# A change to a kernel

A Trainium2 kernel in Tile for eight cores. Each change is traced through the code before it is run; then its result is given, and at the end why.

## The inputs

From the reference program:

~~~python
kernel_name = 'mk_early_fusion_d1_tok_img1024_r4_e53ca8'
~~~

The reference program's inputs, by name, type and shape, before any split over the cores:

~~~text
x: bfloat16 [16, 3, 96, 96]
txt: bfloat16 [16, 32, 256]
L0_tok_cls_token: bfloat16 [1, 1, 256]
L0_tok_cls_pos_embedding: bfloat16 [1, 1, 256]
L0_tok_ln1_g: bfloat16 [768]
L0_tok_ln1_b: bfloat16 [768]
L0_tok_W: bfloat16 [768, 256]
L0_tok_bias: bfloat16 [256]
L0_tok_ln2_g: bfloat16 [256]
L0_tok_ln2_b: bfloat16 [256]
L0_attn_wq: bfloat16 [256, 256]
L0_attn_wk: bfloat16 [256, 256]
L0_attn_wv: bfloat16 [256, 256]
L0_attn_wo: bfloat16 [256, 256]
L0_ffn_gate_w: bfloat16 [8, 256]
L0_ffn_beta: bfloat16 [8]
L0_ffn_gate_proj_w: bfloat16 [8, 256, 512]
L0_ffn_up_proj_w: bfloat16 [8, 256, 512]
L0_ffn_down_proj_w: bfloat16 [8, 512, 256]
L0_ffn_shared_gate_w: bfloat16 [1, 256, 512]
L0_ffn_shared_up_w: bfloat16 [1, 256, 512]
L0_ffn_shared_down_w: bfloat16 [1, 512, 256]
~~~

## The kernel

This version passes the check below.

~~~python
import numpy as np
import concourse.bass as bass
import concourse.tile as tile
from concourse import mybir
from concourse.kernels.custom_comms.operand import DstId, remote_transfer
from concourse.libnrt import PhysicalAddress, get_dma_mask_from_physical, logical_to_physical_core_id
ACT = mybir.ActivationFunctionType
ALU = mybir.AluOpType
AX = mybir.AxisListType
BF = mybir.dt.bfloat16
F32 = mybir.dt.float32
FH = mybir.dt.float16
T = 69
NP = 36
EPS = 1e-5
def input_shard_spec():
    eight = ("core_a", "core_b", "hbm")
    return {"x": (eight, None, None, None), "txt": (eight, None, None)}
def _tables():
    bf = mybir.dt.np(BF)
    def pack(items, rows):
        cols, parts, pos = {}, [], 0
        for name, arr in items:
            full = np.zeros((rows, arr.shape[1]), np.float32)
            full[: arr.shape[0]] = arr
            cols[name] = (pos, arr.shape[1])
            parts.append(full)
            pos += arr.shape[1]
        return np.concatenate(parts, 1), cols
    eye = np.eye(128, dtype=np.float32)
    rot = np.zeros((128, 128), np.float32)
    for i in range(0, 128, 2):
        rot[i + 1, i] = -1.0
        rot[i, i + 1] = 1.0
    m8 = np.zeros((128, 8), np.float32)
    for h in range(8):
        m8[16 * h : 16 * h + 16, h] = 1
    rep = np.zeros((16, 2, 3, 112), np.float32)
    for s_ in range(2):
        for c in range(3):
            for p in range(16):
                rep[p, s_, c, 64 * s_ + 16 * c + p] = 1
    ca, cola = pack([("M8", m8), ("IR", np.concatenate([eye, rot], 1))], 128)
    selh = np.zeros((2, 77, T), np.float32)
    for b in range(2):
        selh[b, 68, 0:NP] = 1
        selh[b, 64, NP] = selh[b, 65, NP] = 1
        for i in range(32):
            selh[b, 32 * b + i, 37 + i] = 1
    selg = np.zeros((77, 100), np.float32)
    selg[67] = 1
    selb = np.zeros((77, 100), np.float32)
    selb[66] = 1
    selt = np.zeros((77, 8), np.float32)
    for i in range(8):
        selt[69 + i, i] = 1
    seqpos = np.concatenate([np.arange(1, 37), [0], np.arange(37, 69)])
    mq = np.where(seqpos[None, :] > seqpos[:, None], -1e30, 0.0).astype(np.float32)
    mk = np.ascontiguousarray(mq.T)
    omega = 1.0 / 10000.0 ** (np.arange(64, dtype=np.float64) / 63)
    y, x = np.meshgrid(np.arange(6), np.arange(6), indexing="ij")
    y = y.reshape(-1)[:, None] * omega[None]
    x = x.reshape(-1)[:, None] * omega[None]
    pe = np.concatenate([np.sin(x), np.cos(x), np.sin(y), np.cos(y)], 1).astype(np.float32)
    pet = np.zeros((T, 256), np.float32)
    pet[:NP] = pe
    cb, colb = pack(
        [("SELH0", selh[0]), ("SELH1", selh[1]), ("SELG", selg), ("SELB", selb), ("SELT", selt), ("MQ", mq), ("MK", mk)], 77)
    freqs = 1.0 / 10000.0 ** (np.arange(0, 16, 2, dtype=np.float64) / 16)
    ang = seqpos[:, None] * freqs[None, :]
    cos = np.repeat(np.cos(ang), 2, axis=1).T
    sin = np.repeat(np.sin(ang), 2, axis=1).T
    cs = np.stack([np.tile(cos, (8, 1)), np.tile(sin, (8, 1))], 1)
    cs = np.concatenate([cs.reshape(128, -1), eye[:, :T]], 1)
    return rep.reshape(16, -1).astype(bf), ca.astype(bf), cola, cb.astype(bf), colb, cs.astype(np.float32), pet
def _to_rank0(arm, buf, src, sem):
    rank = arm.logical % 8
    node = arm.node_id_4 & 1
    first = (arm.logical - rank) % 128
    here = logical_to_physical_core_id(first + rank, node, trn_type="TRN2")
    there = logical_to_physical_core_id(first, node, trn_type="TRN2")
    pa = PhysicalAddress.from_phys(there)
    return remote_transfer(
        dst_ids=[DstId(rid=pa.rid, pnc=pa.pnc)],
        dma_engine_mask=get_dma_mask_from_physical(here, there),
        remote_sem=sem,
        src=src,
        dst=buf[:, rank],
    )
def _arrivals(arm):
    node = arm.node_id_4 & 1
    phys = [logical_to_physical_core_id(i, node, trn_type="TRN2") for i in range(8)]
    return sum(get_dma_mask_from_physical(p, phys[0]).bit_count() for p in phys[1:])
def kernel(tc, ins, outs):
    nc = tc.nc
    rep, ca, cola, cb_, colb, cs, pet = _tables()
    rdram = nc.inline_tensor(rep, name="ktab_r")
    adram = nc.inline_tensor(ca, name="ktab_a")
    bdram = nc.inline_tensor(cb_, name="ktab_b")
    fdram = nc.inline_tensor(cs, name="ktab_f")
    pdram = nc.inline_tensor(pet, name="ktab_p")
    mm = nc.tensor.matmul
    V_, A_, G_ = nc.vector, nc.scalar, nc.gpsimd
    def bc(ap, shape):
        return ap.broadcast_to(shape)
    with tc.sbuf_pool(name="sb", bufs=1) as sb:
        def S(shape, name, dt=BF):
            return sb.tile(shape, dt, name=name)
        X = S([112, 2, 36, 16], "X")
        Wt = S([112, 8, 256], "Wt")
        gb1 = S([16, 2, 48], "gb1")
        R = S([16, 2, 3, 112], "R")
        A = S([128, ca.shape[1]], "A")
        B = S([77, cb_.shape[1]], "B")
        CSt = S([128, 3, T], "CSt", F32)
        tt = S([77, 256], "tt")
        betab = S([T, 8], "betab")
        dum = S([128, 512], "dum")
        ones = S([128, 1], "ones")
        V_.memset(X[32:64], 0.0)
        V_.memset(dum[:], 0.0)
        V_.memset(ones[:], 1.0)
        V_.memset(Wt[32:64], 0.0)
        pe0 = S([T, 256], "pe0", F32)
        def load_x(eng, b, c):
            eng.dma_start(
                out=X[16 * c : 16 * c + 16, b].rearrange("p (g w) j -> p g (w j)", w=6),
                in_=ins["x"][b, c].rearrange("(h p) w -> p h w", p=16),
            )
        Wsrc = ins["L0_tok_W"][:, :].rearrange("(p s q c) d -> s c p q d", p=16, s=2, q=8, c=3)
        def load_w(eng, s, c):
            eng.dma_start(out=Wt[64 * s + 16 * c : 64 * s + 16 * c + 16], in_=Wsrc[s, c])
        nc.gpsimd.dma_start(out=gb1[:, 0], in_=ins["L0_tok_ln1_g"][:].rearrange("(p f) -> p f", p=16))
        nc.gpsimd.dma_start(out=gb1[:, 1], in_=ins["L0_tok_ln1_b"][:].rearrange("(p f) -> p f", p=16))
        nc.gpsimd.dma_start(out=R[:].rearrange("p s c d -> p (s c d)"), in_=rdram[:, :])
        load_x(nc.gpsimd, 0, 2)
        load_x(nc.gpsimd, 1, 2)
        load_x(nc.sync, 0, 0)
        load_x(nc.scalar, 0, 1)
        load_x(nc.sync, 1, 0)
        load_x(nc.scalar, 1, 1)
        load_w(nc.sync, 0, 0)
        load_w(nc.scalar, 0, 1)
        load_w(nc.sync, 1, 0)
        load_w(nc.scalar, 1, 1)
        load_w(nc.sync, 0, 2)
        load_w(nc.scalar, 1, 2)
        nc.scalar.dma_start(out=B[:], in_=bdram[:, :])
        nc.scalar.preload_act_table_set("natural_log_exp_and_others")
        nc.gpsimd.dma_start(out=A[:], in_=adram[:, :])
        nc.gpsimd.dma_start(out=tt[66:67], in_=ins["L0_tok_bias"][:].unsqueeze(0))
        nc.gpsimd.dma_start(out=tt[67:68], in_=ins["L0_tok_ln2_g"][:].unsqueeze(0))
        nc.gpsimd.dma_start(out=tt[68:69], in_=ins["L0_tok_ln2_b"][:].unsqueeze(0))
        nc.gpsimd.dma_start(out=tt[65:66], in_=ins["L0_tok_cls_pos_embedding"][0])
        nc.gpsimd.dma_start(out=tt[64:65], in_=ins["L0_tok_cls_token"][0])
        nc.sync.dma_start(out=tt[0:64], in_=ins["txt"][:, :, :].rearrange("b t d -> (b t) d"))
        nc.sync.dma_start(out=pe0[:], in_=pdram[:, :])
        wraw = {}
        for n in "kqvo":
            wraw[n] = S([128, 2, 256], "wraw_" + n)
            nc.sync.dma_start(out=wraw[n][:], in_=ins["L0_attn_w" + n][:, :].rearrange("(o p) i -> p o i", p=128))
        nc.gpsimd.dma_start(out=CSt[:].rearrange("p a t -> p (a t)"), in_=fdram[:, :])
        nc.gpsimd.dma_start(out=tt[69:77], in_=ins["L0_ffn_gate_w"][:, :])
        nc.gpsimd.dma_start(out=betab[:], in_=ins["L0_ffn_beta"][:].partition_broadcast(T))
        wg, wu, wd = [], [], []
        for e in range(9):
            if e == 0:
                gsrc, usrc, dsrc = (ins["L0_ffn_shared_%s_w" % n][0] for n in ("gate", "up", "down"))
            else:
                gsrc, usrc, dsrc = (ins["L0_ffn_%s_proj_w" % n][e - 1] for n in ("gate", "up", "down"))
            g = S([128, 2, 512], "wg%d" % e)
            u = S([128, 2, 512], "wu%d" % e)
            d = S([128, 4, 256], "wd%d" % e)
            nc.sync.dma_start(out=g[:], in_=gsrc.rearrange("(k p) m -> p k m", p=128))
            nc.sync.dma_start(out=u[:], in_=usrc.rearrange("(k p) m -> p k m", p=128))
            nc.sync.dma_start(out=d[:], in_=dsrc.rearrange("(m p) h -> p m h", p=128))
            wg.append(g)
            wu.append(u)
            wd.append(d)
        def ka(name, rows=128):
            p, n = cola[name]
            return A[0:rows, p : p + n]
        def kb(name, rows=77):
            p, n = colb[name]
            return B[0:rows, p : p + n]
        I128 = ka("IR")[:, 0:128]
        IR = ka("IR")
        I69 = ka("IR", T)[:, 0:T]
        I69F = CSt[0:T, 2]
        epsc = S([128, 1], "epsc", F32)
        V_.memset(epsc[:], EPS)
        mhalf = S([T, 1], "mhalf", F32)
        V_.memset(mhalf[:], -0.5)
        onef = S([1, 1], "onef", F32)
        V_.memset(onef[:], 1.0)
        V = [S([T, 16, 17], "V%d" % b, FH) for b in range(2)]
        every = [S([T, 8, 256], "every%d" % b) for b in range(2)]
        GX = S([112, 2, 36, 8], "GX")
        GL = S([112, 2, 36, 8], "GL")
        X2 = S([112, 2, 36, 8], "X2")
        I128F = S([128, 128], "I128F", F32)
        t2T = S([128, 2, 128], "t2T", F32)
        varT = S([128, 128], "varT", F32)
        V_.memset(t2T[:], 0.0)
        V_.memset(varT[:], 1.0)
        M8 = S([128, 8, T], "M8", FH)
        for b in range(2):
            G_.memset(V[b][:], 1.0)
            G_.memset(every[b][:], 0.0)
        with tc.psum_pool(name="pa", bufs=1) as ps:
            def P1(shape, name):
                return ps.tile(shape, F32, name=name, tag="one", bufs=7)
            man = tc.manual_schedule(engines={mybir.EngineType.PE, mybir.EngineType.DVE, mybir.EngineType.Activation})
            man.__enter__()
            def rstd_of(out, var, eps, power=-0.5):
                A_.activation(out, var, ACT.Ln, bias=eps)
                A_.activation(out, out, ACT.Exp, scale=power)
            def dummy(n):
                for i in range(n):
                    mm(dps[:, 0:256], lhsT=dum[:, 0:128], rhs=dum[:, 0:256], start=True, stop=True)
            dps = ps.tile([128, 512], F32, name="dps", tag="acc", bufs=1)
            dummy(16)
            gbp = P1([112, 2, 8], "gbp")
            gbv = gb1[:].rearrange("p i (s q c) -> p i s q c", s=2, c=3)
            for s_ in range(2):
                for c in range(3):
                    mm(gbp[:], lhsT=R[:, s_, c], rhs=gbv[:, :, s_, :, c], start=(s_ + c == 0), stop=(s_ + c == 3))
            gbb = S([112, 2, 8], "gbb")
            gbf = S([112, 8], "gbf", F32)
            V_.tensor_copy(gbb[:], gbp[:])
            V_.tensor_copy(gbf[:], gbp[:, 0])
            for b in range(2):
                V_.tensor_copy(X[64:112, b, :, 0:8], X[0:48, b, :, 8:16])
            V_.tensor_tensor(GX[:], X[:, :, :, 0:8], bc(gbb[:, 0:1].unsqueeze(1), [112, 2, 36, 8]), op=ALU.mult)
            for k in range(8):
                V_.scalar_tensor_tensor(
                    GL[:, :, :, k], X[:, :, :, k], gbf[:, k : k + 1], GX[:, :, :, k], op0=ALU.mult, op1=ALU.subtract
                )
            A_.activation(X2[:], X[:, :, :, 0:8], ACT.Square)
            G_.tensor_copy(I128F[:], I128)
            gct = P1([128, 2, 2], "gct")
            dummy(3)
            for c in range(2):
                for k in range(8):
                    mm(gct[:, c], lhsT=Wt[:, k, 128 * c : 128 * c + 128], rhs=gbb[:, :, k],
                       start=(c == 0 and k == 0), stop=False, skip_group_check=True)
            sB = P1([128, 2, 2, 36], "sB")
            for i, src in ((0, X), (1, X2)):
                for k in range(8):
                    mm(sB[:, i], lhsT=bc(ones[0:112], [112, 128]), rhs=src[:, :, :, k], start=(k == 0), stop=(k == 7))
            zt = P1([128, 2, 2, 36], "zt")
            for c in range(2):
                for k in range(8):
                    mm(zt[:, c], lhsT=Wt[:, k, 128 * c : 128 * c + 128], rhs=GX[:, :, :, k],
                       start=(c == 0 and k == 0), stop=False, skip_group_check=True)
            for c in range(2):
                mm(gct[:, c, 1:2], lhsT=tt[64:69, 128 * c : 128 * c + 128], rhs=kb("SELB")[64:69, 0:1],
                   start=False, stop=(c == 1), skip_group_check=True)
            for c in range(2):
                for k in range(8):
                    mm(zt[:, c], lhsT=Wt[:, k, 128 * c : 128 * c + 128], rhs=GL[:, :, :, k],
                       start=False, stop=(c == 1 and k == 7), skip_group_check=True)
            g2 = P1([100, 256], "g2")
            mm(g2[:], lhsT=kb("SELG")[64:69], rhs=tt[64:69], start=True, stop=True)
            hpt = P1([T, 2, 256], "hpt")
            hp = hpt[:]
            for b in range(2):
                mm(hp[:, b], lhsT=kb("SELH%d" % b)[0:69], rhs=tt[0:69], start=True, stop=True, skip_group_check=True)
            gcs = S([128, 2, 2], "gcs", F32)
            negmu = S([128, 72], "negmu", F32)
            musq = S([128, 72], "musq", F32)
            std1 = S([128, 72], "std1", F32)
            v0 = S([128, 2, 72], "v0", F32)
            epst = S([100, 1], "epst", F32)
            def flat(ap):
                return ap.rearrange("p b t -> p (b t)")
            def toks(t):
                return t[:].rearrange("p (b t) -> p b t", b=2)[:, :, 0:36]
            vT = toks(varT)
            V_.tensor_scalar(negmu[:], flat(sB[:, 0]), -1.0 / 768, None, op0=ALU.mult)
            A_.activation(musq[:], flat(sB[:, 0]), ACT.Square, scale=1.0 / 768)
            V_.scalar_tensor_tensor(
                vT, sB[:, 1], 1.0 / 768, musq[:].rearrange("p (b t) -> p b t", b=2), op0=ALU.mult, op1=ALU.subtract
            )
            A_.activation(std1[:].rearrange("p (b t) -> p b t", b=2), vT, ACT.Ln, bias=epsc[:])
            A_.activation(std1[:], std1[:], ACT.Exp, scale=0.5)
            V_.tensor_copy(gcs[:], gct[:])
            for c in range(2):
                V_.tensor_scalar(v0[:, c], negmu[:], gcs[:, c, 0:1], None, op0=ALU.mult)
            for c in range(2):
                V_.scalar_tensor_tensor(v0[:, c], std1[:], gcs[:, c, 1:2], v0[:, c], op0=ALU.mult, op1=ALU.add)
            for c in range(2):
                V_.tensor_tensor(
                    t2T[:, c].rearrange("p (b t) -> p b t", b=2)[:, :, 0:36],
                    v0[:, c].rearrange("p (b t) -> p b t", b=2), zt[:, c], op=ALU.add,
                )
            wqk = S([128, 2, 2, 2, 2, 128], "wqk")
            wv = S([128, 2, 256], "wv")
            wo = S([128, 2, 256], "wo")
            gT = S([128, 2, 8], "gT")
            def prep_qk(i, ic, copy):
                p = P1([128, 2, 2, 128], "wp")
                for o in range(2):
                    mm(p[:, o], lhsT=wraw["qk"[i]][:, o, 128 * ic : 128 * ic + 128], rhs=IR, start=True, stop=True)
                copy(wqk[:, ic, i], p[:].rearrange("p o r d -> p r o d"))
            def prep_vo(n, dst, copy):
                p = P1([128, 2, 256], "wp")
                for ic in range(2):
                    for o in range(2):
                        mm(
                            p[:, ic, 128 * o : 128 * o + 128],
                            lhsT=wraw[n][:, o, 128 * ic : 128 * ic + 128],
                            rhs=I128,
                            start=True,
                            stop=True,
                        )
                copy(dst[:], p[:])
            def acopy(out, in_):
                A_.activation(out, in_, ACT.Copy)
            h = [S([T, 256], "h%d" % b, F32) for b in range(2)]
            bst = S([100, 6], "bst", F32)
            mv2 = S([100, 2], "mv2", F32)
            rs2 = S([100, 1], "rs2", F32)
            t3 = S([100, 256], "t3", F32)
            g2s = S([100, 256], "g2s", F32)
            A_.activation(g2s[:], g2[:], ACT.Copy)
            prep_qk(1, 0, acopy)
            dummy(2)
            t2p = P1([100, 257], "t2p")
            mm(t2p[:, 256:257], lhsT=varT[:, 0:100], rhs=I128F[:, 0:1], start=True, stop=True)
            for c in range(2):
                mm(t2p[:, 128 * c : 128 * c + 128], lhsT=t2T[:, c, 0:100], rhs=I128F[:], start=True, stop=True)
            for b in range(2):
                V_.tensor_tensor(h[b][:], hp[:, b], pe0[:], op=ALU.add)
            V_.tensor_scalar(epst[:], t2p[:, 256:257], EPS, EPS, op0=ALU.add, op1=ALU.mult)
            V_.bn_stats(bst[:], t2p[:, 0:256])
            V_.bn_aggr(mv2[:], bst[:])
            rstd_of(rs2[:], mv2[:, 1:2], epst[:])
            V_.scalar_tensor_tensor(t3[:], t2p[:, 0:256], mv2[:, 0:1], g2s[:], op0=ALU.subtract, op1=ALU.mult)
            prep_qk(1, 1, acopy)
            G_.tensor_copy(M8[:], bc(ka("M8").unsqueeze(2), [128, 8, T]))
            def LN2(b):
                lo = 64 * b
                V_.scalar_tensor_tensor(
                    h[b][0:36], t3[lo : lo + 36], rs2[lo : lo + 36], h[b][0:36], op0=ALU.mult, op1=ALU.add
                )
            norms, live = {}, {}
            def LNS(src, name, b):
                LNT(src, name, b)
                LNR(name, b)
            def LNT(src, name, b):
                st = S([T, 6], "%sst_%d" % (name, b), F32)
                mv = S([T, 2], "%smv_%d" % (name, b), F32)
                rs = S([T, 1], "%srs_%d" % (name, b), F32)
                norms[name, b] = mv, rs
                V_.bn_stats(st[:], src[:])
                V_.bn_aggr(mv[:], st[:])
            def LNR(name, b, pool=False):
                mv, rs = norms[name, b]
                if pool:
                    V_.tensor_scalar(mv[:, 1:2], mv[:, 1:2], EPS, None, op0=ALU.add)
                    G_.tensor_tensor(rs[:], mv[:, 1:2], mhalf[:], op=ALU.pow)
                else:
                    rstd_of(rs[:], mv[:, 1:2], epsc[0:T])
            def LNA(dst, src, name, b):
                mv, rs = norms[name, b]
                V_.tensor_scalar(dst[:], src[:], mv[:, 0:1], rs[:], op0=ALU.subtract, op1=ALU.mult)
            def FLIP(key, src, n):
                p = live[key] = P1([128, n, T], "flip")
                for k in range(n):
                    mm(p[:, k], lhsT=src[:, 128 * k : 128 * k + 128], rhs=I69F, start=True, stop=True)
            def vcopy(out, in_):
                V_.tensor_copy(out, in_)
            def SPLIT(dst, key, copy=None):
                p = live[key]
                (copy or acopy)(dst[:, 0], p[:])
                V_.tensor_tensor(dst[:, 1], p[:], dst[:, 0], op=ALU.subtract)
            two = range(2)
            xnw = [S([128, 2, 2, T], "xn%d" % b, FH) for b in two]
            xn = [t[:, 0] for t in xnw]
            cbr = [S([128, 8, 70], "cbr%d" % b, FH) for b in two]
            xc = [S([128, 8, 2, 70], "xc%d" % b, FH) for b in two]
            h1 = [S([T, 256], "h1_%d" % b, F32) for b in two]
            xa = [S([T, 256], "xa_%d" % b, F32) for b in two]
            xf = [S([T, 256], "xf_%d" % b, F32) for b in two]
            xaT = [S([128, 2, 2, T], "xaT%d" % b, FH) for b in two]
            rc = [S([128, 2, 4, T], "rc_%d" % b, F32) for b in two]
            qkT = [S([128, 2, 2, T], "qkT%d" % b, FH) for b in two]
            kx = [S([128, 2, 8, T], "kx%d" % b, FH) for b in two]
            negmax = [S([T, 4, 4], "negmax_%d" % b) for b in two]
            PT = [S([T, 4, 4, T], "PT_%d" % b, FH) for b in two]
            On = [S([T, 2, 128], "On_%d" % b, F32) for b in two]
            OT = [S([128, 2, 2, T], "OT_%d" % b, FH) for b in two]
            rec = [S([T, 2, 8], "rec_%d" % b, F32) for b in two]
            def QK(b):
                for r in range(2):
                    qk = live["qk", b, r] = P1([128, 4, T], "qk")
                    for i in (1, 0):
                        for o in range(2):
                            for k in range(2):
                                mm(
                                    qk[:, i * 2 + o],
                                    lhsT=wqk[:, k, i, r, o, :],
                                    rhs=xaT[b][:, 0, k],
                                    start=(k == 0),
                                    stop=(k == 1),
                                )
            def VV(b):
                vp = P1([T, 256], "vp")
                for w in range(2):
                    for k in range(2):
                        mm(vp[:], lhsT=xaT[b][:, w, k], rhs=wv[:, k, :], start=(k + w == 0), stop=(k + w == 2))
                A_.activation(V[b][:, :, 0:16], vp[:].rearrange("t (h d) -> t h d", h=16), ACT.Copy)
            def RC(b, r):
                V_.tensor_tensor(rc[b][:, r], live["qk", b, r][:], bc(CSt[:, r : r + 1], [128, 4, T]), op=ALU.mult)
            def RA(b):
                V_.tensor_tensor(qkT[b][:].rearrange("p i o t -> p (i o) t"), rc[b][:, 0], rc[b][:, 1], op=ALU.add)
            def KX(b, o):
                V_.tensor_tensor(kx[b][:, o], bc(qkT[b][:, 1, o : o + 1], [128, 8, T]), M8[:], op=ALU.mult)
            def SC(b, u):
                sc = live["sc", b, u] = P1([T, 4, T], "sc")
                o, j = u // 2, u % 2
                mm(sc[:], lhsT=I69, rhs=bc(kb("MQ", T).unsqueeze(1), [T, 4, T]), start=True, stop=False)
                mm(sc[:], lhsT=qkT[b][:, 0, o, :], rhs=kx[b][:, o, 4 * j : 4 * j + 4, :], start=False, stop=True)
            def MX(b, u):
                V_.tensor_reduce(negmax[b][:, u], live["sc", b, u][:], axis=AX.X, op=ALU.max, negate=True)
            def ST(b, u):
                sT = live["sT", b, u] = P1([T, 4, T], "sT")
                o, j = u // 2, u % 2
                mm(sT[:], lhsT=I69, rhs=bc(kb("MK", T).unsqueeze(1), [T, 4, T]), start=True, stop=False, skip_group_check=True)
                for hd in range(4):
                    mm(sT[:, hd], lhsT=kx[b][:, o, 4 * j + hd, :], rhs=qkT[b][:, 0, o, :], start=False, stop=False, skip_group_check=True)
                for hd in range(4):
                    mm(sT[:, hd], lhsT=bc(negmax[b][:, u, hd : hd + 1], [T, T]), rhs=I69, start=False, stop=(hd == 3), skip_group_check=True)
            def EX(b, u):
                A_.activation(PT[b][:, u], live["sT", b, u][:], ACT.Exp, scale=0.25)
            def AV(b, u):
                if u % 2 == 0:
                    live["av", b, u // 2] = P1([T, 8, 17], "av")
                av = live["av", b, u // 2]
                for hd in range(4):
                    mm(av[:, 4 * (u % 2) + hd, :], lhsT=PT[b][:, u, hd, :], rhs=V[b][:, 4 * u + hd, :], start=True, stop=True)
            def NM(b, o):
                av = live["av", b, o]
                V_.reciprocal(rec[b][:, o], av[:, :, 16])
                V_.tensor_tensor(
                    On[b][:, o].rearrange("t (h d) -> t h d", h=8),
                    av[:, :, 0:16],
                    bc(rec[b][:, o].unsqueeze(2), [T, 8, 16]),
                    op=ALU.mult,
                )
            def FO(b, o):
                FLIP(("ot", b, o), On[b][:, o], 1)
            def FS(b, o, copy=None):
                SPLIT(OT[b][:, :, o : o + 1], ("ot", b, o), copy)
            def WO(b):
                wp = live["wo", b] = P1([T, 256], "wop")
                for k in range(2):
                    for w in range(2):
                        mm(wp[:], lhsT=OT[b][:, w, k], rhs=wo[:, k], start=(k + w == 0), stop=(k + w == 2))
            def RES(b):
                V_.tensor_tensor(h1[b][:], live["wo", b][:], h[b][:], op=ALU.add)
            bl = [S([T, 8], "bl_%d" % b, F32) for b in two]
            top = [S([T, 8], "top_%d" % b, F32) for b in two]
            sg = [S([T, 8], "sg_%d" % b, F32) for b in two]
            ce = [S([T, 8], "ce_%d" % b) for b in two]
            def GATE(b):
                lg = live["lg", b] = P1([T, 8], "lg")
                for i in range(2):
                    for k in range(2):
                        mm(lg[:], lhsT=xnw[b][:, i, k], rhs=gT[:, k, :], start=(k + i == 0), stop=(k + i == 2))
            def PICK(b):
                lg = live["lg", b]
                V_.tensor_tensor(bl[b][:], lg[:], betab[:], op=ALU.add)
                A_.activation(sg[b][:], lg[:], ACT.Tanh, scale=0.5)
                V_.max(top[b][:], bl[b][:])
                V_.tensor_scalar(sg[b][:], sg[b][:], 0.5, 0.5, op0=ALU.mult, op1=ALU.add)
                V_.scalar_tensor_tensor(ce[b][:], bl[b][:], top[b][:, 1:2], sg[b][:], op0=ALU.is_ge, op1=ALU.mult)
            def SPREAD(b):
                for g in range(2):
                    cbp = P1([128, 4, T], "cbp")
                    for e in range(4):
                        mm(cbp[:, e], lhsT=bc(ce[b][:, 4 * g + e : 4 * g + e + 1], [T, 128]), rhs=I69, start=True, stop=True)
                    acopy(cbr[b][:, 4 * g : 4 * g + 4, 0:T], cbp[:])
            def XC(b):
                for g in range(2):
                    V_.tensor_tensor(
                        xc[b][:, 4 * g : 4 * g + 4, :, 0:T],
                        bc(xn[b][:, :, 0:T].unsqueeze(1), [128, 4, 2, T]),
                        bc(cbr[b][:, 4 * g : 4 * g + 4, 0:T].unsqueeze(2), [128, 4, 2, T]),
                        op=ALU.mult,
                    )
            def UG(e, b):
                G = P1([128, 4 * T], "G")[:]
                for m in range(4):
                    for k in range(2):
                        mm(G[:, m * T : m * T + T], lhsT=wg[e][:, k, 128 * m : 128 * m + 128], rhs=xn[b][:, k, 0:T], start=(k == 0), stop=(k == 1))
                sl = live["sl", e, b] = sb.tile([128, 4 * T], BF, name="sl", tag="sl", bufs=6)
                A_.activation(sl[:], G, ACT.Silu)
            def UU(e, b):
                U = P1([128, 4 * T], "U")[:]
                for m in range(4):
                    for k in range(2):
                        rhs = xn[b][:, k, 0:T] if e == 0 else xc[b][:, e - 1, k, 0:T]
                        mm(U[:, m * T : m * T + T], lhsT=wu[e][:, k, 128 * m : 128 * m + 128], rhs=rhs, start=(k == 0), stop=(k == 1))
                hh = live["hh", e, b] = sb.tile([128, 4, T], BF, name="hh", tag="hh", bufs=4)
                V_.tensor_tensor(hh[:].rearrange("p m t -> p (m t)"), live["sl", e, b][:], U, op=ALU.mult)
            def UP(e, b):
                UG(e, b)
                UU(e, b)
            def DOWN(e, b):
                hh = live["hh", e, b]
                for m in range(2):
                    for k in range(4):
                        mm(
                            acc[:, b, m], lhsT=wd[e][:, k, 128 * m : 128 * m + 128], rhs=hh[:, k],
                            start=(e == 0 and b == 0 and k == 0 and m == 0), stop=(e == 8 and k == 3 and m == 1),
                            skip_group_check=True,
                        )
            dummy(8)
            LN2(0)
            LNS(h[0], "a", 0)
            LN2(1)
            prep_qk(0, 0, acopy)
            LNA(xa[0], h[0], "a", 0)
            dummy(6)
            FLIP("xa0", xa[0], 2)
            LNS(h[1], "a", 1)
            SPLIT(xaT[0], "xa0")
            prep_qk(0, 1, acopy)
            LNA(xa[1], h[1], "a", 1)
            QK(0)
            FLIP("xa1", xa[1], 2)
            SPLIT(xaT[1], "xa1")
            RC(0, 0)
            RC(0, 1)
            prep_vo("v", wv, acopy)
            RA(0)
            QK(1)
            KX(0, 0)
            VV(0)
            RC(1, 0)
            SC(0, 0)
            MX(0, 0)
            SC(0, 1)
            KX(0, 1)
            VV(1)
            MX(0, 1)
            RC(1, 1)
            prep_vo("o", wo, acopy)
            ttp = P1([128, 2, 8], "ttp")
            for k in range(2):
                mm(ttp[:, k, :], lhsT=tt[:, 128 * k : 128 * k + 128], rhs=kb("SELT"), start=True, stop=True)
            A_.activation(gT[:], ttp[:], ACT.Copy)
            seq = [(b, u) for b in two for u in range(4)]
            NS = len(seq)
            def pe_step(t):
                if t + 2 < NS:
                    SC(*seq[t + 2])
                if t < NS:
                    ST(*seq[t])
                if 0 <= t - 2 < NS:
                    AV(*seq[t - 2])
            def dve_mx(t):
                if t + 2 < NS:
                    MX(*seq[t + 2])
            def act_ex(t):
                if t < NS:
                    EX(*seq[t])
            pe_step(0); act_ex(0); dve_mx(0); RA(1); KX(1, 0)
            pe_step(1); act_ex(1); dve_mx(1)
            pe_step(2); act_ex(2); dve_mx(2); KX(1, 1)
            pe_step(3); act_ex(3); dve_mx(3); NM(0, 0)
            pe_step(4); FO(0, 0); act_ex(4); FS(0, 0); dve_mx(4)
            pe_step(5); act_ex(5); dve_mx(5); NM(0, 1)
            pe_step(6); FO(0, 1); act_ex(6); FS(0, 1)
            pe_step(7); WO(0); act_ex(7); NM(1, 0); RES(0); LNT(h1[0], "f", 0)
            pe_step(8); FO(1, 0); FS(1, 0)
            LNR("f", 0)
            nc.scalar.preload_act_table_set("silu_and_others")
            dummy(2)
            pe_step(9); NM(1, 1); LNA(xf[0], h1[0], "f", 0)
            dummy(5)
            FO(1, 1); FS(1, 1, vcopy)
            dummy(3)
            FLIP("xf0", xf[0], 2)
            WO(1)
            SPLIT(xnw[0], "xf0", vcopy)
            RES(1)
            dummy(3)
            GATE(0)
            LNT(h1[1], "f", 1)
            LNR("f", 1, pool=True)
            PICK(0)
            co_ = tc.collective(replica_groups=[list(range(8))], shared_outs=[e[:] for e in every], sems=2)
            co = co_.__enter__()
            acc = ps.tile([128, 2, 2, T], F32, name="acc", tag="acc", bufs=1)
            UP(0, 0)
            UG(1, 0)
            LNA(xf[1], h1[1], "f", 1)
            SPREAD(0)
            UG(2, 0)
            FLIP("xf1", xf[1], 2)
            XC(0)
            DOWN(0, 0)
            SPLIT(xnw[1], "xf1")
            UU(1, 0)
            GATE(1)
            UU(2, 0)
            PICK(1)
            DOWN(1, 0)
            UG(0, 1)
            UU(0, 1)
            SPREAD(1)
            DOWN(2, 0)
            UP(3, 0)
            XC(1)
            DOWN(0, 1)
            order = [(4, 0), (1, 1), (5, 0), (2, 1), (6, 0), (3, 1), (7, 0), (4, 1), (8, 0), (5, 1), (6, 1), (7, 1), (8, 1)]
            prev = (3, 0)
            for unit in order:
                UP(*unit)
                DOWN(*prev)
                prev = unit
            DOWN(*prev)
            out = outs[0][:, :, :].rearrange("(r b) t d -> b t r d", b=2)
            man.__exit__(None, None, None)
            for b in range(2):
                h2 = S([128, 2, T], "h2_%d" % b, FH)
                A_.activation(h2[:], acc[:, b], ACT.Copy)
                fo = P1([T, 256], "fo")
                for m in range(2):
                    mm(fo[:, 128 * m : 128 * m + 128], lhsT=h2[:, m], rhs=I128, start=True, stop=True)
                V_.tensor_tensor(every[b][:, 0], fo[:], h1[b][:], op=ALU.add)
                for arm in tc.SwitchCoreId([mybir.EngineType.Pool], n=512):
                    if arm.logical % 8:
                        co.remote_dma_fused([_to_rank0(arm, every[b], every[b][:, 0], co.sems[b].sem)])
                    else:
                        co.wait_entry_barrier(synchronizes=[every[b][:]])
                        co.wait_inc(co.sems[b], _arrivals(arm), acquire=[every[b][:]])
                dst = out[b]
                for lo, hi, at, eng in ((0, 36, 1, nc.sync), (36, 37, 0, nc.scalar), (37, 69, 37, nc.gpsimd)):
                    eng.dma_start(out=dst[at : at + hi - lo], in_=every[b][lo:hi])
            co_.__exit__(None, None, None)
~~~

## The check

Each version is built for the chip and then run in the instruction-level simulator with its race detector on. The run must end, and the outputs must be finite and agree with the reference within bounds. A version can fail by a data race, a semaphore race, a deadlock, NaN or inf, wrong values, a read of memory that it has not written, or a refusal by the build. The simulator fills memory that was never written with NaN and refuses most reads of bytes that still belong to an earlier tile. Tile gives a tile its slot at its first write; tiles of one tag take their slots in the order in which the code first writes them, while other ready work may be reordered; a deadlock over slots is found when the kernel is built.

## Change 1, to the kernel above

~~~diff
--- before.py
+++ after.py
@@ -146,15 +146,15 @@
         load_w(nc.sync, 0, 2)
         load_w(nc.scalar, 1, 2)
         nc.scalar.dma_start(out=B[:], in_=bdram[:, :])
+        nc.scalar.dma_start(out=pe0[:], in_=pdram[:, :])
         nc.scalar.preload_act_table_set("natural_log_exp_and_others")
-        nc.gpsimd.dma_start(out=A[:], in_=adram[:, :])
         nc.gpsimd.dma_start(out=tt[66:67], in_=ins["L0_tok_bias"][:].unsqueeze(0))
         nc.gpsimd.dma_start(out=tt[67:68], in_=ins["L0_tok_ln2_g"][:].unsqueeze(0))
         nc.gpsimd.dma_start(out=tt[68:69], in_=ins["L0_tok_ln2_b"][:].unsqueeze(0))
         nc.gpsimd.dma_start(out=tt[65:66], in_=ins["L0_tok_cls_pos_embedding"][0])
         nc.gpsimd.dma_start(out=tt[64:65], in_=ins["L0_tok_cls_token"][0])
         nc.sync.dma_start(out=tt[0:64], in_=ins["txt"][:, :, :].rearrange("b t d -> (b t) d"))
-        nc.sync.dma_start(out=pe0[:], in_=pdram[:, :])
+        nc.sync.dma_start(out=A[:], in_=adram[:, :])
         wraw = {}
         for n in "kqvo":
             wraw[n] = S([128, 2, 256], "wraw_" + n)
@@ -219,7 +219,7 @@
                 for i in range(n):
                     mm(dps[:, 0:256], lhsT=dum[:, 0:128], rhs=dum[:, 0:256], start=True, stop=True)
             dps = ps.tile([128, 512], F32, name="dps", tag="acc", bufs=1)
-            dummy(16)
+            dummy(13)
             gbp = P1([112, 2, 8], "gbp")
             gbv = gb1[:].rearrange("p i (s q c) -> p i s q c", s=2, c=3)
             for s_ in range(2):
@@ -227,17 +227,17 @@
                     mm(gbp[:], lhsT=R[:, s_, c], rhs=gbv[:, :, s_, :, c], start=(s_ + c == 0), stop=(s_ + c == 3))
             gbb = S([112, 2, 8], "gbb")
             gbf = S([112, 8], "gbf", F32)
+            for b in range(2):
+                V_.tensor_copy(X[64:112, b, :, 0:8], X[0:48, b, :, 8:16])
             V_.tensor_copy(gbb[:], gbp[:])
             V_.tensor_copy(gbf[:], gbp[:, 0])
-            for b in range(2):
-                V_.tensor_copy(X[64:112, b, :, 0:8], X[0:48, b, :, 8:16])
             V_.tensor_tensor(GX[:], X[:, :, :, 0:8], bc(gbb[:, 0:1].unsqueeze(1), [112, 2, 36, 8]), op=ALU.mult)
-            for k in range(8):
+            for k in range(6):
                 V_.scalar_tensor_tensor(
                     GL[:, :, :, k], X[:, :, :, k], gbf[:, k : k + 1], GX[:, :, :, k], op0=ALU.mult, op1=ALU.subtract
                 )
             A_.activation(X2[:], X[:, :, :, 0:8], ACT.Square)
-            G_.tensor_copy(I128F[:], I128)
+            A_.activation(I128F[:], I128, ACT.Copy)
             gct = P1([128, 2, 2], "gct")
             dummy(3)
             for c in range(2):
@@ -256,16 +256,6 @@
             for c in range(2):
                 mm(gct[:, c, 1:2], lhsT=tt[64:69, 128 * c : 128 * c + 128], rhs=kb("SELB")[64:69, 0:1],
                    start=False, stop=(c == 1), skip_group_check=True)
-            for c in range(2):
-                for k in range(8):
-                    mm(zt[:, c], lhsT=Wt[:, k, 128 * c : 128 * c + 128], rhs=GL[:, :, :, k],
-                       start=False, stop=(c == 1 and k == 7), skip_group_check=True)
-            g2 = P1([100, 256], "g2")
-            mm(g2[:], lhsT=kb("SELG")[64:69], rhs=tt[64:69], start=True, stop=True)
-            hpt = P1([T, 2, 256], "hpt")
-            hp = hpt[:]
-            for b in range(2):
-                mm(hp[:, b], lhsT=kb("SELH%d" % b)[0:69], rhs=tt[0:69], start=True, stop=True, skip_group_check=True)
             gcs = S([128, 2, 2], "gcs", F32)
             negmu = S([128, 72], "negmu", F32)
             musq = S([128, 72], "musq", F32)
@@ -278,22 +268,35 @@
                 return t[:].rearrange("p (b t) -> p b t", b=2)[:, :, 0:36]
             vT = toks(varT)
             V_.tensor_scalar(negmu[:], flat(sB[:, 0]), -1.0 / 768, None, op0=ALU.mult)
+            for k in range(6, 8):
+                V_.scalar_tensor_tensor(
+                    GL[:, :, :, k], X[:, :, :, k], gbf[:, k : k + 1], GX[:, :, :, k], op0=ALU.mult, op1=ALU.subtract
+                )
             A_.activation(musq[:], flat(sB[:, 0]), ACT.Square, scale=1.0 / 768)
             V_.scalar_tensor_tensor(
                 vT, sB[:, 1], 1.0 / 768, musq[:].rearrange("p (b t) -> p b t", b=2), op0=ALU.mult, op1=ALU.subtract
             )
             A_.activation(std1[:].rearrange("p (b t) -> p b t", b=2), vT, ACT.Ln, bias=epsc[:])
             A_.activation(std1[:], std1[:], ACT.Exp, scale=0.5)
+            for k in range(8):
+                for c in range(2):
+                    mm(zt[:, c], lhsT=Wt[:, k, 128 * c : 128 * c + 128], rhs=GL[:, :, :, k],
+                       start=False, stop=(c == 1 and k == 7), skip_group_check=True)
+            g2 = P1([100, 256], "g2")
+            mm(g2[:], lhsT=kb("SELG")[64:69], rhs=tt[64:69], start=True, stop=True)
+            hpt = P1([T, 2, 256], "hpt")
+            hp = hpt[:]
+            for b in range(2):
+                mm(hp[:, b], lhsT=kb("SELH%d" % b)[0:69], rhs=tt[0:69], start=True, stop=True, skip_group_check=True)
             V_.tensor_copy(gcs[:], gct[:])
             for c in range(2):
                 V_.tensor_scalar(v0[:, c], negmu[:], gcs[:, c, 0:1], None, op0=ALU.mult)
             for c in range(2):
                 V_.scalar_tensor_tensor(v0[:, c], std1[:], gcs[:, c, 1:2], v0[:, c], op0=ALU.mult, op1=ALU.add)
-            for c in range(2):
-                V_.tensor_tensor(
-                    t2T[:, c].rearrange("p (b t) -> p b t", b=2)[:, :, 0:36],
-                    v0[:, c].rearrange("p (b t) -> p b t", b=2), zt[:, c], op=ALU.add,
-                )
+            V_.tensor_tensor(
+                t2T[:].rearrange("p c (b t) -> p c b t", b=2)[:, :, :, 0:36],
+                v0[:].rearrange("p c (b t) -> p c b t", b=2), zt[:], op=ALU.add,
+            )
             wqk = S([128, 2, 2, 2, 2, 128], "wqk")
             wv = S([128, 2, 256], "wv")
             wo = S([128, 2, 256], "wo")
~~~

### Trace

1. Hunks in order.
   - Loads: `pe0` moves from the sync queue to the scalar queue, ahead of the table preload. `A` moves from gpsimd to sync, after `tt[0:64]`.
   - `dummy(16)` becomes `dummy(13)`; it writes `dps`, tag "acc".
   - The two `X[64:112]` copies move ahead of `gbb` and `gbf`. The first GL loop shrinks to `range(6)`. `I128F` is written by ScalarE instead of GpSimd.
   - The `zt` GL matmuls, `g2` and `hpt` move below the `std1` activations. The GL matmul loops swap to k outer, c inner.
   - `GL` for k = 6, 7 is written after `negmu`.
   - The two `t2T` adds become one add over both c.

2. Loads. Is `pe0` written under that name before its first read? `pe0 = S([T, 256], "pe0", F32)` stands above the load functions. The read is `V_.tensor_tensor(h[b][:], hp[:, b], pe0[:], ...)`, well after. Source and shape are unchanged: `pdram` is 69 by 256 fp32 and there is no cast, so a scalar-queue (HWDGE) DMA may carry it. `A` is bf16 on both sides, again with no cast, so sync may carry it. Its readers are `I128F`, the prep matmuls (`IR`, `I128`), `M8`, the later `I69` uses and the last `fo` matmuls (`I128`). All of them come after the DMA in the code, so Tile places a wait on its completion.

3. Can the new load order hold something up for ever? Everything ahead of `A` on sync is a load into a fresh bufs=1 tile. Among compute instructions, the X and Wt loads wait at most on `V_.memset(X[32:64], 0.0)` or `V_.memset(Wt[32:64], 0.0)`, which stand at the head of DVE's work. None waits on PE, ACT or a late DVE instruction. ACT waiting for `A` at `I128F` therefore waits on a queue that never waits on ACT's later work.

4. Dummies. `dps` is written 13 times instead of 16, each with start and stop, and its values are never read. The first write remains the first use of tag "acc". The later `acc` tile takes the slot after the last `dps` write, as before. Closed.

5. X copies. They read `X[0:48, b, :, 8:16]`, whose partitions 0–15, 16–31 and 32–47 come from `load_x` with c = 0, 1, 2, for both b. They write partitions 64–111, columns 0–7. `GX` reads `X[:, :, :, 0:8]` on 112 partitions: 0–47 are loaded, 48–63 hold the memset zero, 64–111 are copied. Columns 8–15 of 64–111 stay unwritten and nothing reads them. Since `GX` still follows both copies on DVE, this closes. Does DVE now waiting for X before `gbb` close a cycle? PE's `gct` waits for `gbb`, but X comes from DMA, which does not wait for PE. No.

6. `I128F` on ScalarE: `A_.activation(I128F[:], I128, ACT.Copy)`, bf16 SBUF to fp32 SBUF, 128 by 128. The Trainium skill's ScalarE page says cheap functions such as copy are in every table set, so the preloaded set serves it. Copies of 0 and 1 are exact. The readers are the `t2p` matmuls, later in the code, and Tile adds the cross-engine wait. GpSimd loses one instruction; its next one, `M8`, reads `A` directly and never needed `I128F`. Closed.

7. GL split. Manual schedule keeps the written order on PE, DVE and ACT.
   - DVE: `gbb`, `gbf`, `GX`, GL 0..5, `negmu`, GL 6 and 7, `vT`, `gcs`, `v0`, `t2T`.
   - PE: `gbp`, dummies, `gct`, `sB`, `zt` with GX, `gct` with tt, `zt` with GL, `g2`, `hpt`, `wp`, dummies, `t2p`.
   - ACT: `X2`, `I128F`, `musq`, `std1` twice, `g2s`, and the copy of `wp`.

   `negmu` waits for `sB`, which needs X, `ones` and `X2`; none of those is behind `negmu`. GL 6 and 7 then run, and PE's GL matmuls wait for them, having already issued `sB`. `vT` waits for `musq`, which waits for `sB` and `I128F`. `gcs` waits for `gct` with tt, ahead of the GL matmuls on PE. `t2T` waits for the last GL matmul, which needs only GL and `Wt`. No cycle.

8. Does any matmul read a GL column before it is written? k = 0..5 are written in the first loop and 6, 7 in `range(6, 8)`. Both stand above the matmul loop in the code, so each matmul is traced after its write. GL partitions 0–111 are all covered, and `gbf` and `GX` are bufs=1 tiles still live. The inputs of `scalar_tensor_tensor` start at partition 0. Closed.

9. `zt` accumulation. The GX pass has `start=(c == 0 and k == 0)`: it clears the bank bits once, c = 0 columns accumulate, and c = 1, k = 0 finds its bits clear and overwrites. The GL pass has start=False throughout. With the swapped loops the first trips are (k0,c0), (k0,c1); a middle one is (4,0); the last is (7,1), and `stop=(c == 1 and k == 7)` is still the last matmul. Bits in both halves are set by then, so all 16 add. The sum has the same terms. The `gct` matmuls between the passes have start=False and their own bank. Closed.

10. PSUM slots. First-write order of tag "one": `gbp`, `gct`, `sB`, `zt`, `g2`, `hpt`, `wp`, `t2p`. It is unchanged. With 7 slots, the eighth tile, `t2p`, takes the slot of `gbp`, whose last readers are the `gbb` and `gbf` copies, long before. The next `wp` (`prep_qk(1, 1)`) finds the slots of `gct` and `sB` free: their last readers, `gcs` and `vT`, stand ahead of `t2T` on DVE. Then `LN2(0)` onwards takes the rest after readers already in order. No slot wait points forward.

11. Bank sharing between DVE and ACT on `sB`: `negmu` reads on DVE, `musq` on ACT, `vT` on DVE. The order among these is the same, and GL 6 and 7 touch SBUF only. The Trainium skill's PSUM page warns that simultaneous reads of one bank × quadrant collide even if both only read; Tile serializes a same-bank pair of two engines within a tensor. Closed.

12. The merged add. Out: `t2T` [128,2,128] viewed as c 2, b 2, t 64, cut to 36. The element strides are 128, 64, 1, so c and b fold into 4 steps of 64. `v0` is [128,2,72], contiguous, viewed as [128,2,2,36]; `zt` is [128,2,2,36], contiguous. Shapes agree. One input is PSUM, the other SBUF. Is a third free dim legal? `XC` uses an operand with steps 70, 0, 1 over 4, 2, 69, which does not fold, and an operand is a 4-D layout on the SBUF page; here everything folds anyway. Columns 36–63 and 100–127 keep their memset zeros. Values equal the two former adds: b = 0 lands in 0–35, b = 1 in 64–99, for each c.

13. Moved names: `hp` and `g2` are defined before `g2s` and `h[b]` use them. `g2` and `hpt` read `tt[64:69]` and `tt[0:69]`, written by the named DMAs. Nothing reads either ahead of its matmul.

14. Weighing. No fault was met. The riskiest new access is the GL read for k = 6, 7 after the split. It closes with `for k in range(6, 8)` traced above the matmul loop, and with `sB` standing ahead of those matmuls on PE so that `negmu` cannot hold them up. The forecast is that the version passes.

Verdict before the run: it passes the check (chance of passing: 95 in 100).

### Result

The version passed the check.

## Why change 1 passed

A near version read memory that it had not written, or went out of bounds:

~~~text
concourse.bass_interp.WorkerFailure: Worker process crashed during simulation: 1 (exit code 1), 2 (exit code 1), 3 (exit code 1), 4 (exit code 1), 5 (exit code 1), 6 (exit code 1), 7 (exit code 1), 8 (exit code 1)
Worker 1 raised RuntimeError: Attempt to read data for sbuf tensor GL_214 (id: 57) accessed memory that's uninitialized
(The other workers' errors are in this exception's `raised`, and on stderr.)
~~~

From that version to this one (the hunks that bear on the fault; 2 others are left out):

~~~diff
--- before.py
+++ after.py
@@ -257,14 +257,4 @@
                 mm(gct[:, c, 1:2], lhsT=tt[64:69, 128 * c : 128 * c + 128], rhs=kb("SELB")[64:69, 0:1],
                    start=False, stop=(c == 1), skip_group_check=True)
-            g2 = P1([100, 256], "g2")
-            mm(g2[:], lhsT=kb("SELG")[64:69], rhs=tt[64:69], start=True, stop=True)
-            hpt = P1([T, 2, 256], "hpt")
-            hp = hpt[:]
-            for b in range(2):
-                mm(hp[:, b], lhsT=kb("SELH%d" % b)[0:69], rhs=tt[0:69], start=True, stop=True, skip_group_check=True)
-            for k in range(8):
-                for c in range(2):
-                    mm(zt[:, c], lhsT=Wt[:, k, 128 * c : 128 * c + 128], rhs=GL[:, :, :, k],
-                       start=False, stop=(c == 1 and k == 7), skip_group_check=True)
             gcs = S([128, 2, 2], "gcs", F32)
             negmu = S([128, 72], "negmu", F32)
@@ -289,4 +279,14 @@
             A_.activation(std1[:].rearrange("p (b t) -> p b t", b=2), vT, ACT.Ln, bias=epsc[:])
             A_.activation(std1[:], std1[:], ACT.Exp, scale=0.5)
+            for k in range(8):
+                for c in range(2):
+                    mm(zt[:, c], lhsT=Wt[:, k, 128 * c : 128 * c + 128], rhs=GL[:, :, :, k],
+                       start=False, stop=(c == 1 and k == 7), skip_group_check=True)
+            g2 = P1([100, 256], "g2")
+            mm(g2[:], lhsT=kb("SELG")[64:69], rhs=tt[64:69], start=True, stop=True)
+            hpt = P1([T, 2, 256], "hpt")
+            hp = hpt[:]
+            for b in range(2):
+                mm(hp[:, b], lhsT=kb("SELH%d" % b)[0:69], rhs=tt[0:69], start=True, stop=True, skip_group_check=True)
             V_.tensor_copy(gcs[:], gct[:])
             for c in range(2):
~~~

The change delays `GL[:, :, :, k]` for k = 6 and 7: the first loop becomes `for k in range(6)`, and `for k in range(6, 8)` now follows `negmu`. The easiest break is a `zt` matmul with `rhs=GL[:, :, :, k]` placed above that second loop. Tile derives the dependency from what has been traced so far, so such a matmul gets no wait on a write that comes later in the code.

The near version does exactly this. Its `for k in range(8):` matmul loop stands after the `gct` matmuls on `tt` and those of `g2` and `hpt`, above `gcs` and hence above `negmu` and the second GL loop. Columns 6 and 7 of the single-buffered `GL` had no writer yet, and the message names `GL_214` as read uninitialized. The message gives no column; 6 and 7 are likely, being the only ones written later.

Here the matmul loop stands after `A_.activation(std1[:], std1[:], ACT.Exp, scale=0.5)`, below both GL loops, so all eight columns have a traced writer and PE waits for DVE. No cycle follows: `negmu` needs `sB`, whose matmuls precede the GL matmuls on PE. The rule comes from the code order and the message.

On a chip. No chip run of this version is shown, and a pass in the simulator leaves that open.

The trace in hindsight. The forecast was right. Step 8 decided it: it asked whether a matmul reads a GL column before its write and placed both GL loops above the matmul loop. Step 7 closed the opposite danger, a cycle through `sB`.

Step 10 is right in "It is unchanged": before the change the matmuls of `zt` with GL came before `g2`, as now, so the order `gbp`, `gct`, `sB`, `zt`, `g2`, `hpt`, `wp`, `t2p` recounts as stated. Steps 9 and 12 recount correctly: 16 GL matmuls, and steps 128 and 64 folding into 4 blocks.

Step 4 is inexact in "`dps` is written 13 times instead of 16": these numbers count the first call of `dummy` only, and later calls write `dps` too (45 writes in all instead of 48). Its conclusion holds.

The pass settles, for the simulator, the doubts over the load order, the ScalarE `I128F` copy and the merged add.

To carry over. When a loop that fills a tile is split and its tail moved down under Tile, check that every reader of the late slices stands below the tail in the code, and that nothing the tail follows on its engine waits for those readers.
